# A change to a kernel

A Trainium2 kernel in raw Bass. Each change is traced through the code before it is run; then its result is given, and at the end why.

## The reference

~~~python
import numpy as np
import jax
import jax.numpy as jnp
def _softmax(x, axis=-1):
    return jax.nn.softmax(x, axis=axis)
def _gelu(x):
    return jax.nn.gelu(x, approximate=True)
def _silu(x):
    return jax.nn.silu(x)
def _sigmoid(x):
    return jax.nn.sigmoid(x)
def _layernorm(x, axis=-1, eps=1e-05):
    m = jnp.mean(x, axis=axis, keepdims=True)
    v = jnp.var(x, axis=axis, keepdims=True)
    return (x - m) / jnp.sqrt(v + eps)
def _scatter_add(tgt, idx, src, axis=0):
    return tgt.at[idx].add(src)
def _segment_sum(src, seg, n):
    return jax.ops.segment_sum(src, seg, n)
kernel_name = 'mk_rec_standalone_d1_rec_r8_1d18ba'
def setup_inputs(seed: int=0):
    np.random.seed(seed)
    _w = jnp.asarray
    def _rec_inputs():
        import jax
        import jax.numpy as jnp
        _rk = jax.random.key(seed)
        r_X = jax.random.randint(jax.random.fold_in(_rk, 1), (2048, 39), 0, 1000, jnp.int32)
        return r_X
    r_X = _rec_inputs()
    def _L0_rec_setup():
        import jax, jax.numpy as jnp
        import numpy as np
        NUM_FIELDS = 39
        VOCAB_PER_FIELD = 1000
        EMB = 64
        HEADS = 2
        LAYERS = 3
        BATCH = 2048
        FLAT = NUM_FIELDS * EMB
        def _mhsa(x, Wq, Wk, Wv, Wr):
            B, n, D = x.shape
            dh = D // HEADS
            q = (x @ Wq).reshape(B, n, HEADS, dh)
            k = (x @ Wk).reshape(B, n, HEADS, dh)
            v = (x @ Wv).reshape(B, n, HEADS, dh)
            scores = jnp.einsum('bihd,bjhd->bhij', q, k)
            attn = jax.nn.softmax(scores, axis=-1)
            out = jnp.einsum('bhij,bjhd->bihd', attn, v).reshape(B, n, D)
            out = out + x @ Wr
            return jax.nn.relu(out)
        key = jax.random.key(seed)
        ks = jax.random.split(key, 12)
        X = jax.random.randint(ks[0], (BATCH, NUM_FIELDS), 0, VOCAB_PER_FIELD, dtype=jnp.int64 if jax.config.jax_enable_x64 else jnp.int32)
        emb_table = jax.random.normal(ks[1], (NUM_FIELDS * VOCAB_PER_FIELD, EMB), jnp.float32) * 0.05
        WQ = jax.random.normal(ks[2], (LAYERS, EMB, EMB), jnp.float32) * 0.05
        WK = jax.random.normal(ks[3], (LAYERS, EMB, EMB), jnp.float32) * 0.05
        WV = jax.random.normal(ks[4], (LAYERS, EMB, EMB), jnp.float32) * 0.05
        WR = jax.random.normal(ks[5], (LAYERS, EMB, EMB), jnp.float32) * 0.05
        W1 = jax.random.normal(ks[6], (FLAT, 512), jnp.float32) * 0.02
        b1 = jnp.zeros((512,), jnp.float32)
        W2 = jax.random.normal(ks[7], (512, 256), jnp.float32) * 0.02
        b2 = jnp.zeros((256,), jnp.float32)
        W3 = jax.random.normal(ks[8], (256, 1), jnp.float32) * 0.02
        b3 = jnp.zeros((1,), jnp.float32)
        Wlin = jax.random.normal(ks[9], (FLAT, 1), jnp.float32) * 0.02
        return {'X': X, 'emb_table': emb_table, 'WQ': WQ, 'WK': WK, 'WV': WV, 'WR': WR, 'W1': W1, 'b1': b1, 'W2': W2, 'b2': b2, 'W3': W3, 'b3': b3, 'Wlin': Wlin}
    _L0_rec_all = _L0_rec_setup()
    _L0_rec_in = {k: v for k, v in _L0_rec_all.items() if k in ('emb_table', 'WQ', 'WK', 'WV', 'WR', 'W1', 'b1', 'W2', 'b2', 'W3', 'b3', 'Wlin')}
    del _L0_rec_all
    return {'r_X': r_X, 'L0_rec_emb_table': _L0_rec_in['emb_table'], 'L0_rec_WQ': _L0_rec_in['WQ'], 'L0_rec_WK': _L0_rec_in['WK'], 'L0_rec_WV': _L0_rec_in['WV'], 'L0_rec_WR': _L0_rec_in['WR'], 'L0_rec_W1': _L0_rec_in['W1'], 'L0_rec_b1': _L0_rec_in['b1'], 'L0_rec_W2': _L0_rec_in['W2'], 'L0_rec_b2': _L0_rec_in['b2'], 'L0_rec_W3': _L0_rec_in['W3'], 'L0_rec_b3': _L0_rec_in['b3'], 'L0_rec_Wlin': _L0_rec_in['Wlin']}
def reference(r_X, L0_rec_emb_table, L0_rec_WQ, L0_rec_WK, L0_rec_WV, L0_rec_WR, L0_rec_W1, L0_rec_b1, L0_rec_W2, L0_rec_b2, L0_rec_W3, L0_rec_b3, L0_rec_Wlin):
    import jax
    import jax.numpy as jnp
    def _L0_rec_ref(X, emb_table, WQ, WK, WV, WR, W1, b1, W2, b2, W3, b3, Wlin):
        import jax, jax.numpy as jnp
        import numpy as np
        NUM_FIELDS = 39
        VOCAB_PER_FIELD = 1000
        EMB = 64
        HEADS = 2
        LAYERS = 3
        BATCH = 2048
        FLAT = NUM_FIELDS * EMB
        def _mhsa(x, Wq, Wk, Wv, Wr):
            B, n, D = x.shape
            dh = D // HEADS
            q = (x @ Wq).reshape(B, n, HEADS, dh)
            k = (x @ Wk).reshape(B, n, HEADS, dh)
            v = (x @ Wv).reshape(B, n, HEADS, dh)
            scores = jnp.einsum('bihd,bjhd->bhij', q, k)
            attn = jax.nn.softmax(scores, axis=-1)
            out = jnp.einsum('bhij,bjhd->bihd', attn, v).reshape(B, n, D)
            out = out + x @ Wr
            return jax.nn.relu(out)
        offsets = jnp.arange(NUM_FIELDS, dtype=X.dtype) * VOCAB_PER_FIELD
        embed_x = emb_table[X + offsets[None, :]]
        att = embed_x
        for i in range(LAYERS):
            att = _mhsa(att, WQ[i], WK[i], WV[i], WR[i])
        B = att.shape[0]
        att_output = jax.nn.relu(att.reshape(B, FLAT) @ Wlin)
        h = embed_x.reshape(B, FLAT)
        h = jax.nn.relu(h @ W1 + b1)
        h = jax.nn.relu(h @ W2 + b2)
        dnn_output = jax.nn.relu(h @ W3 + b3)
        return jax.nn.sigmoid(att_output + dnn_output)
    y = _L0_rec_ref(r_X, L0_rec_emb_table, L0_rec_WQ, L0_rec_WK, L0_rec_WV, L0_rec_WR, L0_rec_W1, L0_rec_b1, L0_rec_W2, L0_rec_b2, L0_rec_W3, L0_rec_b3, L0_rec_Wlin)
    return y
_drawn_inputs = setup_inputs
def setup_inputs(seed=0):
    import zlib
    import numpy as np
    out = dict(_drawn_inputs(seed))
    spreads = {'L0_rec_b1': (0.0, 0.8), 'L0_rec_b2': (0.0, 0.8)}
    factors = {'L0_rec_emb_table': 8.0,
     'L0_rec_WQ': 8.0,
     'L0_rec_WK': 8.0,
     'L0_rec_WV': 8.0,
     'L0_rec_WR': 8.0,
     'L0_rec_W1': 8.0,
     'L0_rec_W2': 8.0,
     'L0_rec_W3': 8.0,
     'L0_rec_Wlin': 8.0}
    for name, (base, spread) in spreads.items():
        noise = np.random.default_rng([zlib.crc32(name.encode()), seed]).standard_normal(out[name].shape)
        drawn = base * np.exp(spread * noise) if base else spread * noise
        out[name] = jnp.asarray(drawn.astype(out[name].dtype))
    for name, factor in factors.items():
        out[name] = (out[name] * factor).astype(out[name].dtype)
    return out
~~~

## The kernel

This version passes the check below. Lines that stand in the diff are not repeated here, as marked.

~~~python
from contextlib import ExitStack
import concourse.bass as bass
from concourse import mybir
F32 = mybir.dt.float32
F32R = mybir.dt.float32r
I32 = mybir.dt.int32
ALU = mybir.AluOpType
ACTF = mybir.ActivationFunctionType
AX = mybir.AxisListType
def autoint(nc, X, table, WQ, WK, WV, WR, W1, b1, W2, b2, W3, b3, Wlin, out):
    BATCH, F = X.shape
    VOCAB = table.shape[0] // F
    D = table.shape[1]
    L = WQ.shape[0]
    H = 2
    DH = D // H
    N1, N2 = W1.shape[1], W2.shape[1]
    TB = 128
    TILES = BATCH // TB
    NP = TB // 2
    UP = 4
    C = UP * F
    UL = NP // UP
    NU = L * UL
    SL = 4
    GROUPS = NU // SL
    XC = NP * F
    FC = (F + 1) // 2
    LASTW = (F - 2 * (FC - 1)) * D
# ... lines 30 to 35 stand in the diff
    with ctx:
        def sb(name, shape, dt=F32):
            return ctx.enter_context(nc.sbuf_tensor(name, shape, dt))
        def bank(name):
            return ctx.enter_context(nc.psum_tensor(name, [128, W], F32))
# ... lines 41 to 54 stand in the diff
        b1_b = sb("b1_b", [128, N1])
        b2_b = sb("b2_b", [128, N2])
        w3_b = sb("w3_b", [128, N2])
        b3_b = sb("b3_b", [128, 1])
        wl_in = sb("wl_in", [F, 2, D])
        wl = sb("wl", [128, F])
        idx_in = sb("idx_in", [128, TILES, F], I32)
        f_off = sb("f_off", [128, F], I32)
        idx = sb("idx", [128, TILES * F], I32)
        idx_t = sb("idx_t", [128, F], I32)
# ... lines 65 to 80 stand in the diff
        h1T = sb("h1T", [128, KC, 128])
        h2 = sb("h2", [128, N2])
        h2w = sb("h2w", [128, N2])
        dnn = sb("dnn", [128, TILES])
        att_o = sb("att_o", [128, TILES])
# ... lines 86 to 94 stand in the diff
        pre_pool = sem("pre_pool")
        pre_dve = sem("pre_dve")
        pre_pe = sem("pre_pe")
        weights_ready = sem("weights_ready")
        idx_ready = sem("idx_ready")
        gathered = sem("gathered")
        tr_ps = sem("tr_ps")
        embT_ready = sem("embT_ready")
        l1_ps = sem("l1_ps")
        h1_ready = sem("h1_ready")
# ... lines 105 to 110 stand in the diff
        red_done = sem("red_done")
        dchain = sem("dchain")
# ... lines 113 to 120 stand in the diff
        t_ps = sem("t_ps")
        m_ready = sem("m_ready")
        mt_ps = sem("mt_ps")
        hi_ready = sem("hi_ready")
        mhl_ready = sem("mhl_ready")
        e_ps = sem("e_ps")
        p_ready = sem("p_ready")
        o_ps = sem("o_ps")
        rden_ready = sem("rden_ready")
        att_ready = sem("att_ready")
        pre_ready = sem("pre_ready")
        x_new = sem("x_new")
        fin_pe = sem("fin_pe")
        fin_dve = sem("fin_dve")
        fin_act = sem("fin_act")
        stored = sem("stored")
        LD_W = 16 * (2 + 2 * L + 2 * L + 2)
        LD_D = 16 * 7
# ... lines 139 to 155 stand in the diff
            sp.dma_start(w_in[:, 0:L, :], WQ.rearrange("l d c -> d l c")).then_inc(ld_w, 16)
            sp.dma_start(w_in[:, L:2 * L, :], WK.rearrange("l d c -> d l c")).then_inc(ld_w, 16)
            sp.wait_ge(pre_pool, 1)
            for l in range(L):
                for e in range(2):
                    lo = 64 * e
                    sp.dma_start(w_all[lo:lo + D, l, 256 + lo:256 + lo + D], WR[l]).then_inc(ld_w, 16)
                    sp.dma_start(w_all[lo:lo + D, l, 384:384 + D], WV[l]).then_inc(ld_w, 16)
            for e in range(2):
                sp.dma_start(wl_in[:, e, :], Wlin.rearrange("(f d) o -> f (d o)", f=F)).then_inc(ld_w, 16)
            sp.dma_start(w1[:, 0:FC - 1, :],
                         W1[0:(FC - 1) * 128, :].rearrange("(c p) n -> p c n", p=128)).then_inc(ld_d, 16)
            sp.dma_start(w1[0:LASTW, FC - 1, :], W1[(FC - 1) * 128:, :]).then_inc(ld_d, 16)
            sp.dma_start(w2[:], W2.rearrange("(c p) n -> p c n", p=128)).then_inc(ld_d, 16)
            sp.dma_start(b1_b[:], b1[None, :].to_broadcast([128, N1])).then_inc(ld_d, 16)
            sp.dma_start(b2_b[:], b2[None, :].to_broadcast([128, N2])).then_inc(ld_d, 16)
            sp.dma_start(w3_b[:], W3.rearrange("n o -> o n").to_broadcast([128, N2])).then_inc(ld_d, 16)
            sp.dma_start(b3_b[:], b3[None, :].to_broadcast([128, 1])).then_inc(ld_d, 16)
            sp.wait_ge(fin_act, 1)
            sp.dma_start(out.rearrange("(t p) o -> t (p o)", p=128), y_out[:]).then_inc(stored, 16)
            sp.wait_ge(stored, 16)
        @block.gpsimd
        def _(pool):
            nc.gpsimd.memset(w_all[:], 0.0).then_inc(pre_pool, 1)
            nc.gpsimd.iota(f_off[:], pattern=[[VOCAB, F]], base=0, channel_multiplier=0).then_inc(pre_pool, 1)
            nc.gpsimd.memset(ident[:], 0.0).then_inc(pre_pool, 1)
            nc.gpsimd.memset(sel_f[:], 0.0).then_inc(pre_pool, 1)
# ... lines 183 to 193 stand in the diff
                        out=emb[:, f * D:(f + 1) * D], out_offset=None, in_=table,
                        in_offset=bass.IndirectOffsetOnAxis(ap=idx_t[:, f:f + 1], axis=0),
                    ).then_inc(gathered, 16)
            pool.wait_ge(idx_ready, 1)
            nc.gpsimd.tensor_copy(idx_t[:], idx[:, 0:F]).then_inc(idx_copied, 1)
            pool.wait_ge(idx_copied, 1)
            gather()
            def lin(tile):
                pool.wait_ge(x_new, tile * NU + NU)
                nc.gpsimd.tensor_tensor(prod[:], xs[:, L * XC:(L + 1) * XC].rearrange("p (n f) -> p n f", f=F),
                                        wl[:, None, :].to_broadcast([128, NP, F]), ALU.mult).then_inc(lin_free, 1)
            with pool.Fori(0, TILES - 1) as tile:
                pool.wait_ge(tr_ps, (tile + 1) * NB)
                nc.gpsimd.tensor_copy(idx_t[:], idx[:, bass.ds((tile + 1) * F, F)]).then_inc(idx_copied, 1)
                pool.wait_ge(idx_copied, tile + 2)
                pool.sem_inc(pool_passed, 1)
                gather()
                lin(tile)
            lin(TILES - 1)
        @block.tensor
        def _(pe):
            pe.wait_ge(pre_pool, 5)
            pe.wait_ge(ld_w, LD_W)
            for k in range(2 * L):
                nc.tensor.transpose(Yb[0:D, k * D:(k + 1) * D], w_in[:, k, :], ident[0:D, 0:D])
            nc.tensor.transpose(Tb[0:128, 0:F], wl_in[:].rearrange("f e d -> f (e d)"),
                                ident[0:F, 0:F]).then_inc(pre_pe, 1)
            pe.wait_ge(pre_dve, 1)
# ... lines 222 to 228 stand in the diff
            def embed(tile):
                pe.wait_ge(gathered, (tile + 1) * (16 * F))
                for k in range(NB):
                    if k >= 3:
                        pe.wait_ge(embT_ready, tile * NB + (k - 2))
                    for c in range(BK):
                        n = k * BK + c
                        w = LASTW if n == FC - 1 else 128
                        last = nc.tensor.transpose(TRB[k % 3][0:w, c * 128:(c + 1) * 128],
                                                   emb[:, n * 128:n * 128 + w], ident[:])
                    last.then_inc(tr_ps, 1)
                pe.wait_ge(h_free, tile + 1)
                pe.wait_ge(embT_ready, (tile + 1) * NB)
                for n in range(FC):
# ... lines 243 to 318 stand in the diff
                        for k in range(KC):
                            t = nc.tensor.matmul(Hb[:, 0:N2], h1T[:, k, :], w2[:, k, :], start=(k == 0), stop=(k == KC - 1))
                        t.then_inc(l2_ps, 1)
                each_group(pe, tile, step, last)
            pe.wait_ge(weights_ready, 1)
            pe.wait_ge(ld_d, LD_D)
            with pe.Fori(0, TILES) as tile:
                tile_body(tile)
            pe.wait_ge(red_done, TILES)
            for t in range(TILES):
# ... lines 329 to 364 stand in the diff
                    src = TRB[k % 3]
# ... lines 366 to 394 stand in the diff
            dve.wait_ge(pre_pe, 2)
            for e in range(2):
                lo = 64 * e
# ... lines 398 to 404 stand in the diff
                n = GROUPS // L
                last = nc.vector.tensor_copy(w_grp[:, l * n:(l + 1) * n, :],
                                             w_all[:, l:l + 1, :].to_broadcast([128, n, 512]))
# ... lines 408 to 441 stand in the diff
                                            AX.X, ALU.max).then_inc(m_ready, 1)
            with dve.Fori(0, TILES) as tile:
                for k in range(NB):
                    dve.wait_ge(embT_ready, tile * NB + (k + 1))
                    for e in range(2):
                        for odd in range(2):
                            n = BK - 1 if odd and k == NB - 1 else BK
                            src = embT[64 * odd:64 * odd + D, k * BK:k * BK + n, NP * e:NP * (e + 1)]
# ... lines 450 to 457 stand in the diff
                    if s == 1:
                        dve.wait_ge(l2_ps, tile + 1)
                        nc.vector.tensor_tensor(h2[:], Hb[:, 0:N2], b2_b[:], ALU.add).then_inc(h_free, 1)
# ... lines 461 to 467 stand in the diff
                nc.vector.tensor_reduce(red[:, bass.ds(tile * NP, NP)], prod[:], AX.X, ALU.add).then_inc(red_done, 1)
            dve.wait_ge(fin_pe, 1)
            nc.vector.tensor_scalar(att_o[:], Yb[:, 0:TILES], 0.0, None, ALU.max)
            nc.vector.tensor_scalar(dnn_o[:], dnn[:], b3_b[:, 0:1], 0.0, ALU.add, ALU.max).then_inc(fin_dve, 1)
            dve.wait_ge(fin_dve, 1)
            nc.vector.tensor_tensor(tot[:], att_o[:], dnn_o[:], ALU.add).then_inc(fin_dve, 1)
_INS = ["r_X", "L0_rec_emb_table", "L0_rec_WQ", "L0_rec_WK", "L0_rec_WV", "L0_rec_WR", "L0_rec_W1", "L0_rec_b1",
        "L0_rec_W2", "L0_rec_b2", "L0_rec_W3", "L0_rec_b3", "L0_rec_Wlin"]
def kernel(**inputs):
    import numpy as np
    import concourse.bacc as bacc
    from concourse.bass_utils import run_bass_kernel_spmd
    nc = bacc.Bacc("TRN2", target_bir_lowering=False, num_devices=1)
    arrays, args = {}, []
    for name in _INS:
        a = np.ascontiguousarray(inputs[name])
        arrays[name] = a
        args.append(nc.dram_tensor(name, a.shape, mybir.dt.from_np(a.dtype), kind="ExternalInput").ap())
    out = nc.dram_tensor("y", (inputs["r_X"].shape[0], 1), F32, kind="ExternalOutput").ap()
    autoint(nc, *args, out)
    r = run_bass_kernel_spmd(nc, [arrays], core_ids=[0])
    return r.results[0]["y"]
~~~

## The check

Each version is built for the chip and then run in the instruction-level simulator with its race detector on. The run must end, and the outputs must be finite and agree with the reference within bounds. A version can fail by a data race, a semaphore race, a deadlock, NaN or inf, wrong values, a read of memory that it has not written, or a refusal by the build. The simulator fills memory that was never written with NaN and refuses most reads of bytes that still belong to an earlier tile.

## Change 1, to the kernel above

~~~diff
--- before.py
+++ after.py
@@ -30,6 +30,7 @@
     BK = 4
     NB = FC // BK
     HF = H * F
+    KR = 64 + F
     W = 512
     KC = N1 // 128
     ctx = ExitStack()
@@ -41,14 +42,15 @@
         def sem(name):
             return ctx.enter_context(nc.semaphore(name))
         ident = sb("ident", [128, 128])
-        ones = sb("ones", [128, DH])
-        sel_f = sb("sel_f", [40, UP, 2, 64])
-        sel = sb("sel", [40, UP * 128], F32R)
+        ones = sb("ones", [128, 2, DH])
+        ones_c = sb("ones_c", [128, 1])
+        sel_f = sb("sel_f", [40, UP, KR])
+        sel = sb("sel", [40, UP * KR], F32R)
         w_in = sb("w_in", [D, 2 * L, D])
         wT = sb("wT", [D, 2 * L, D])
         w_all = sb("w_all", [128, L, 4 * 128])
         w_grp = sb("w_grp", [128, GROUPS, 4 * 128])
-        w_yv = sb("w_yv", [128, 2 * 128 + D])
+        w_y = sb("w_y", [128, 2 * 128])
         w_r = sb("w_r", [128, 128])
         w1 = sb("w1", [128, FC, N1])
         w2 = sb("w2", [128, KC, N2])
@@ -65,16 +67,16 @@
         emb = sb("emb", [128, F * D])
         embT = sb("embT", [128, FC, TB])
         xs = sb("xs", [128, (L + 1) * XC])
-        x_slot = sb("x_slot", [128, SL, UP, 64])
-        y_sb = sb("y_sb", [128, 2, UP, H, F])
+        x_bd = sb("x_bd", [128, 2, UP, KR])
+        yv = sb("yv", [128, 2, UP, HF + D])
         v_sb = sb("v_sb", [128, SL, UP, D])
-        s_sb = sb("s_sb", [128, 2, UP, HF])
-        p_sb = sb("p_sb", [128, 2, UP, H, F])
+        s_sb = sb("s_sb", [KR, 2, UP, HF])
+        p_sb = sb("p_sb", [KR, 2, UP, H, F])
         mx = sb("mx", [HF, 2 * UP])
         mhl = sb("mhl", [40, HF], F32R)
         rden = sb("rden", [128, C])
         att = sb("att", [128, C])
-        pre = sb("pre", [128, 2, C])
+        pre = sb("pre", [128, SL, C])
         prod = sb("prod", [128, NP, F])
         red = sb("red", [128, TILES * NP])
         h1 = sb("h1", [128, N1])
@@ -86,9 +88,17 @@
         dnn_o = sb("dnn_o", [128, TILES])
         tot = sb("tot", [128, TILES])
         y_out = sb("y_out", [TILES, 128])
-        Yb, Vb, Tb, Mb, Ob, Hb = (bank(n) for n in ("Yb", "Vb", "Tb", "Mb", "Ob", "Hb"))
-        Sb = [bank("S0"), bank("S1")]
-        TRB = [Tb, Yb, Vb]
+        Yb, Tb, Ob, Hb = (bank(n) for n in ("Yb", "Tb", "Ob", "Hb"))
+        SV = [ctx.enter_context(nc.psum_tensor(n, [128, 2 * W], F32)) for n in ("SV0", "SV1")]
+        PW = HF + D
+        M0 = W + 2 * PW
+        TRB = [Tb, Yb, SV[0]]
+        def sv_view(slot, rows, lo, hi):
+            return SV[slot][rows, :].rearrange("q (b w) -> q b w", w=W)[:, :, 0:2 * PW].rearrange(
+                "q b (p c) -> q b p c", c=PW)[:, :, :, lo:hi]
+        def sv_at(slot, p, rows, lo, hi):
+            at = (p // 2) * W + (p % 2) * PW
+            return SV[slot][rows, at + lo:at + hi]
         ld_w = sem("ld_w")
         ld_i = sem("ld_i")
         ld_d = sem("ld_d")
@@ -105,6 +115,7 @@
         h1T_ps = sem("h1T_ps")
         h1T_ready = sem("h1T_ready")
         l2_ps = sem("l2_ps")
+        x0_ready = sem("x0_ready")
         h_free = sem("h_free")
         lin_free = sem("lin_free")
         idx_copied = sem("idx_copied")
@@ -113,8 +124,8 @@
         pe_passed = sem("pe_passed")
         pool_passed = sem("pool_passed")
         x_copied = sem("x_copied")
+        w_ready = sem("w_ready")
         y_ps = sem("y_ps")
-        v_ps = sem("v_ps")
         y_ready = sem("y_ready")
         s_ps = sem("s_ps")
         s_ready = sem("s_ready")
@@ -139,17 +150,19 @@
         block = ctx.enter_context(nc.Block())
         def each_group(eng, tile, step, last):
             for s in range(SL):
-                step(tile * NU, 0, s, 0)
+                step(tile, 0, s, 0)
             with eng.Fori(1, GROUPS) as g:
                 for s in range(SL):
-                    step(tile * NU + g * SL, g, s, 1)
+                    step(tile, g, s, 1)
             for s in range(SL):
-                step(tile * NU, None, s, 2)
+                step(tile, None, s, 2)
                 last(s)
+        def w_count(tile, g, k):
+            return (tile * GROUPS + g) * 2 + k
         def has(part, s, k):
             return (part == 0 and s - k >= 0) or part == 1 or (part == 2 and s - k < 0)
-        def count(base, part, s, k):
-            return base + (NU if part == 2 else 0) + s - k + 1
+        def count(tile, g, part, s, k):
+            return tile * NU + (NU if part == 2 else g * SL) + s - k + 1
         @block.sync
         def _(sp):
             sp.dma_start(idx_in[:], X.rearrange("(t p) f -> p t f", p=TB)).then_inc(ld_i, 16)
@@ -183,11 +196,14 @@
             pool.wait_ge(pre_pool, 4)
             nc.gpsimd.affine_select(out=ident[:], in_=ident[:], compare_op=ALU.not_equal, fill=1.0, base=0,
                                     pattern=[[-1, 128]], channel_multiplier=1).then_inc(pre_pool, 1)
-            nc.gpsimd.affine_select(out=sel_f[:, :, :, 0:F], in_=sel_f[:, :, :, 0:F], compare_op=ALU.not_equal, fill=-1.0, base=0,
-                                    pattern=[[-2, UP], [-1, 2], [0, F]], channel_multiplier=1).then_inc(pre_pool, 1)
-            pool.wait_ge(pre_pool, 6)
-            nc.gpsimd.affine_select(out=sel_f[:, :, :, 0:F], in_=sel_f[:, :, :, 0:F], compare_op=ALU.not_equal, fill=-1.0, base=-32,
-                                    pattern=[[-2, UP], [-1, 2], [0, F]], channel_multiplier=1).then_inc(pre_pool, 1)
+            for part, row0 in enumerate((0, 32)):
+                for e in range(2):
+                    cols = sel_f[:, :, 64 * e:64 * e + F]
+                    done = nc.gpsimd.affine_select(out=cols, in_=cols, compare_op=ALU.not_equal, fill=-1.0, base=-row0 - e,
+                                                   pattern=[[-2, UP], [0, F]], channel_multiplier=1)
+                done.then_inc(pre_pool, 1)
+                if part == 0:
+                    pool.wait_ge(pre_pool, 6)
             def gather():
                 for f in range(F):
                     nc.gpsimd.indirect_dma_start(
@@ -222,7 +238,7 @@
             for l in range(L):
                 for h in range(H):
                     for e in range(2):
-                        last = nc.tensor.matmul([Vb, Sb[0]][h][64 * e:64 * e + D, l * D:(l + 1) * D],
+                        last = nc.tensor.matmul([SV[1], SV[0]][h][64 * e:64 * e + D, l * D:(l + 1) * D],
                                                 wT[DH * h:DH * (h + 1), l, :],
                                                 wT[DH * h:DH * (h + 1), L + l, :], start=True, stop=True)
             last.then_inc(pre_pe, 1)
@@ -243,76 +259,77 @@
                     w = LASTW if n == FC - 1 else 128
                     last = nc.tensor.matmul(Hb[:], embT[0:w, n, :], w1[0:w, n, :], start=(n == 0), stop=(n == FC - 1))
                 last.then_inc(l1_ps, 1)
-            def step(base, g, s, part):
+            def step(tile, g, s, part):
                 def cnt(k):
-                    return count(base, part, s, k)
+                    return count(tile, g, part, s, k)
+                if has(part, s, 3):
+                    pe.wait_ge(p_ready, cnt(3))
+                    pe.sem_inc(pe_passed, 1)
+                elif has(part, s, 1):
+                    pe.wait_ge(y_ready, cnt(1))
+                    pe.sem_inc(pe_passed, 1)
                 if has(part, s, 2):
                     pe.wait_ge(m_ready, cnt(2))
-                    nc.tensor.transpose(Mb[0:2 * UP, 0:HF], mx[:], ident[0:HF, 0:HF]).then_inc(mt_ps, 1)
-                if has(part, s, 3):
-                    pe.wait_ge(p_ready, cnt(3))
-                elif has(part, s, 1):
-                    pe.wait_ge(y_ready, cnt(1))
-                if has(part, s, 3) or has(part, s, 1):
-                    pe.sem_inc(pe_passed, 1)
+                    nc.tensor.transpose(SV[s % 2][0:2 * UP, M0:M0 + HF], mx[:], ident[0:HF, 0:HF]).then_inc(mt_ps, 1)
                 if has(part, s, 1):
-                    S = Sb[(s - 1) % 2]
+                    pe.wait_ge(x_copied, cnt(1))
                     for p in range(UP):
-                        for e in range(2):
-                            lo = 64 * e
-                            last = nc.tensor.matmul(S[lo:lo + 64, p * HF:(p + 1) * HF],
-                                                    x_slot[lo:lo + D, (s - 1) % SL, p, :],
-                                                    y_sb[lo:lo + D, (s - 1) % 2, p, :, :],
-                                                    start=(p == 0), stop=(p == UP - 1), skip_group_check=True)
+                        last = nc.tensor.matmul(sv_at((s - 1) % 2, p, slice(0, KR), 0, PW),
+                                                x_bd[:, (s - 1) % 2, p, :], yv[:, (s - 1) % 2, p, :],
+                                                start=(p % 2 == 0), stop=(p % 2 == 1), skip_group_check=True)
                     last.then_inc(s_ps, 1)
                 if has(part, s, 0):
-                    pe.wait_ge(x_copied, cnt(0))
-                    pe.sem_inc(pe_passed, 1)
-                    for p in range(UP):
-                        for e in range(2):
-                            lo = 64 * e
-                            last = nc.tensor.matmul(Vb[lo:lo + 64, p * D:(p + 1) * D],
-                                                    x_slot[lo:lo + D, s, p, :],
-                                                    w_yv[lo:lo + D, 256:256 + D], start=True, stop=True)
-                    last.then_inc(v_ps, 1)
+                    if s == 0:
+                        pe.wait_ge(w_ready, w_count(tile, g, 1))
                     for h in range(H):
-                        last = nc.tensor.matmul(Yb[:, h * C:(h + 1) * C], w_yv[:, h * 128:(h + 1) * 128],
-                                                x_slot[:, s, :, 0:F], start=True, stop=True)
+                        last = nc.tensor.matmul(Yb[:, h * C:(h + 1) * C], w_y[:, h * 128:(h + 1) * 128],
+                                                xs[:, bass.ds((g * SL + s) * C, C)], start=True, stop=True)
                     last.then_inc(y_ps, 1)
                 if has(part, s, 2):
                     pe.wait_ge(mhl_ready, cnt(2))
                     for p in range(UP):
-                        last = nc.tensor.matmul(Sb[s % 2][:, p * HF:(p + 1) * HF], sel[:, p * 128:(p + 1) * 128],
+                        last = nc.tensor.matmul(sv_at(s % 2, p, slice(0, KR), 0, HF), sel[:, p * KR:(p + 1) * KR],
                                                 mhl[:], start=False, stop=True, skip_group_check=True)
                     last.then_inc(e_ps, 1)
                 if has(part, s, 1):
                     pe.wait_ge(s_ready, cnt(1))
                     for p in range(UP):
-                        last = nc.tensor.transpose(Tb[0:HF, p * 128:(p + 1) * 128], s_sb[:, (s - 1) % 2, p, :], ident[:])
+                        last = nc.tensor.transpose(Tb[0:HF, p * 128:p * 128 + KR], s_sb[:, (s - 1) % 2, p, :],
+                                                   ident[0:KR, 0:KR])
                     last.then_inc(t_ps, 1)
                 if has(part, s, 3):
-                    if has(part, s, 4):
+                    if part == 1 or has(part, s, 4):
                         pe.wait_ge(pre_ready, cnt(4))
-                    nc.tensor.matmul(Ob[:, 2 * C:3 * C], w_r[:], x_slot[:, (s - 3) % SL, :, 0:F], start=True, stop=True)
-                    for kind in range(2):
-                        for p in range(UP):
-                            for e in range(2):
-                                for h in range(H):
-                                    lo, po = 64 * e, 64 * e + DH * h
-                                    left = (v_sb[lo:lo + F, (s - 3) % SL, p, DH * h:DH * (h + 1)] if kind == 0
-                                            else ones[lo:lo + F, :])
-                                    col = kind * C + p * F
-                                    last = nc.tensor.matmul(Ob[po:po + DH, col:col + F], left,
-                                                            p_sb[lo:lo + F, (s - 3) % 2, p, h, :],
-                                                            start=True, stop=True)
+                    if part == 1 and s < 3:
+                        at = (g * SL + (s - 3)) * C
+                    else:
+                        at = ((NU if part == 2 else g * SL) + s - 3) * C
+                    if s == 3 and part < 2:
+                        pe.wait_ge(w_ready, w_count(tile, g, 2))
+                    nc.tensor.matmul(Ob[:, 2 * C:3 * C], w_r[:], xs[:, bass.ds(at, C)], start=True, stop=True)
+                    for e in range(2):
+                        for h in range(H):
+                            po = 64 * e + DH * h
+                            nc.tensor.matmul(Ob[po:po + DH, C:2 * C], ones[0:KR, e, :], p_sb[:, (s - 3) % 2, :, h, :],
+                                             start=True, stop=True)
+                    for p in range(UP):
+                        for e in range(2):
+                            for h in range(H):
+                                lo, po = 64 * e, 64 * e + DH * h
+                                last = nc.tensor.matmul(Ob[po:po + DH, p * F:(p + 1) * F],
+                                                        v_sb[lo:lo + F, (s - 3) % SL, p, DH * h:DH * (h + 1)],
+                                                        p_sb[lo:lo + F, (s - 3) % 2, p, h, :],
+                                                        start=True, stop=True)
                     last.then_inc(o_ps, 1)
             def tile_body(tile):
                 embed(tile)
+                pe.wait_ge(x0_ready, tile + 1)
+                pe.sem_inc(pe_passed, 1)
                 def last(s):
                     if s == 0:
                         pe.wait_ge(h1_ready, tile + 1)
                         for k in range(KC):
-                            t = nc.tensor.transpose(Vb[:, k * 128:(k + 1) * 128], h1[:, k * 128:(k + 1) * 128], ident[:])
+                            t = nc.tensor.transpose(Yb[:, k * 128:(k + 1) * 128], h1[:, k * 128:(k + 1) * 128], ident[:])
                         t.then_inc(h1T_ps, 1)
                     if s == 1:
                         pe.wait_ge(h1T_ready, tile + 1)
@@ -329,36 +346,36 @@
                 for e in range(2):
                     lo = 64 * e
                     last = nc.tensor.matmul(Yb[lo:lo + NP, t:t + 1], red[lo:lo + D, t * NP:(t + 1) * NP],
-                                            ones[lo:lo + D, 0:1], start=True, stop=True)
+                                            ones_c[lo:lo + D, :], start=True, stop=True)
             last.then_inc(fin_pe, 1)
             pe.wait_ge(fin_dve, 2)
-            nc.tensor.transpose(Vb[0:TILES, 0:128], tot[:], ident[:]).then_inc(fin_pe, 1)
+            nc.tensor.transpose(Tb[0:TILES, 0:128], tot[:], ident[:]).then_inc(fin_pe, 1)
         @block.scalar
         def _(act):
-            def step(base, g, s, part):
+            def step(tile, g, s, part):
                 def cnt(k):
-                    return count(base, part, s, k)
+                    return count(tile, g, part, s, k)
                 if has(part, s, 1):
                     act.wait_ge(s_ps, cnt(1))
-                    nc.scalar.copy(s_sb[:, (s - 1) % 2, :, :].rearrange("q p c -> q (p c)"),
-                                   Sb[(s - 1) % 2][:, 0:UP * HF]).then_inc(s_ready, 1)
+                    nc.scalar.copy(s_sb[:, (s - 1) % 2, :, :].rearrange("q (b p) c -> q b p c", p=2),
+                                   sv_view((s - 1) % 2, slice(0, KR), 0, HF)).then_inc(s_ready, 1)
+                    nc.scalar.copy(v_sb[0:KR, (s - 1) % SL, :, :].rearrange("q (b p) c -> q b p c", p=2),
+                                   sv_view((s - 1) % 2, slice(0, KR), HF, PW))
                 if has(part, s, 0):
-                    act.wait_ge(v_ps, cnt(0))
-                    nc.scalar.copy(v_sb[:, s, :, :].rearrange("q p d -> q (p d)"), Vb[:, 0:UP * D])
                     act.wait_ge(y_ps, cnt(0))
-                    nc.scalar.copy(y_sb[:, s % 2, :, :, :].rearrange("q p h f -> q h p f"),
+                    nc.scalar.copy(yv[:, s % 2, :, 0:HF].rearrange("q p (h f) -> q h p f", h=H),
                                    Yb[:, 0:H * C].rearrange("q (h p f) -> q h p f", h=H, p=UP)).then_inc(y_ready, 1)
+                if has(part, s, 2):
+                    act.wait_ge(e_ps, cnt(2))
+                    nc.scalar.activation(p_sb[:, s % 2, :, :, :].rearrange("q (b p) h f -> q b p (h f)", p=2),
+                                         sv_view(s % 2, slice(0, KR), 0, HF), ACTF.Exp).then_inc(p_ready, 1)
                 if has(part, s, 4):
                     act.wait_ge(pre_ready, cnt(4))
                     if part == 1:
                         at = (g * SL + (s - 4 + UL)) * C
                     else:
                         at = ((NU if part == 2 else 0) + s - 4 + UL) * C
-                    nc.scalar.activation(xs[:, bass.ds(at, C)], pre[:, s % 2, :], ACTF.Relu).then_inc(x_new, 1)
-                if has(part, s, 2):
-                    act.wait_ge(e_ps, cnt(2))
-                    nc.scalar.activation(p_sb[:, s % 2, :, :, :].rearrange("q p h f -> q (p h f)"),
-                                         Sb[s % 2][:, 0:UP * HF], ACTF.Exp).then_inc(p_ready, 1)
+                    nc.scalar.activation(xs[:, bass.ds(at, C)], pre[:, s, :], ACTF.Relu).then_inc(x_new, 1)
             with act.Fori(0, TILES) as tile:
                 for k in range(NB):
                     act.wait_ge(tr_ps, tile * NB + (k + 1))
@@ -366,29 +383,33 @@
                     if k == NB - 1:
                         n = BK - 1
                         nc.scalar.copy(embT[:, k * BK:k * BK + n, :].rearrange("q c b -> q (c b)"), src[:, 0:n * 128])
-                        nc.scalar.copy(embT[0:LASTW, k * BK + n, :], src[0:LASTW, n * 128:]).then_inc(embT_ready, 1)
+                        nc.scalar.copy(embT[0:LASTW, k * BK + n, :], src[0:LASTW, n * 128:W]).then_inc(embT_ready, 1)
                     else:
                         nc.scalar.copy(embT[:, k * BK:(k + 1) * BK, :].rearrange("q c b -> q (c b)"),
-                                       src[:]).then_inc(embT_ready, 1)
+                                       src[:, 0:W]).then_inc(embT_ready, 1)
                 act.wait_ge(lin_free, tile + 1)
                 def last(s):
                     if s == 0:
                         act.wait_ge(h1T_ps, tile + 1)
-                        nc.scalar.activation(h1T[:].rearrange("q k b -> q (k b)"), Vb[:], ACTF.Relu).then_inc(h1T_ready, 1)
+                        nc.scalar.activation(h1T[:].rearrange("q k b -> q (k b)"), Yb[:], ACTF.Relu).then_inc(h1T_ready, 1)
                 each_group(act, tile, step, last)
             act.wait_ge(fin_pe, 2)
-            nc.scalar.activation(y_out[:], Vb[0:TILES, 0:128], ACTF.Sigmoid).then_inc(fin_act, 1)
+            nc.scalar.activation(y_out[:], Tb[0:TILES, 0:128], ACTF.Sigmoid).then_inc(fin_act, 1)
         @block.vector
         def _(dve):
-            nc.vector.memset(x_slot[:], 0.0)
+            nc.vector.memset(x_bd[:], 0.0)
             nc.vector.memset(mhl[:].bitcast(F32), 0.0)
-            nc.vector.memset(ones[:], 1.0).then_inc(h_free, 1)
+            nc.vector.memset(ones[:], 0.0).then_inc(h_free, 1)
             dve.wait_ge(h_free, 1)
             dve.wait_ge(ld_i, 16)
             dve.wait_ge(pre_pool, 7)
             nc.vector.tensor_tensor(idx[:].rearrange("q (t f) -> q t f", f=F), idx_in[:],
                                     f_off[:, None, :].to_broadcast([128, TILES, F]), ALU.add).then_inc(idx_ready, 1)
-            nc.vector.tensor_copy(sel[:], sel_f[:].rearrange("q p e j -> q (p e j)")).then_inc(lin_free, 1)
+            nc.vector.memset(ones_c[:], 1.0)
+            for e in range(2):
+                nc.vector.memset(ones[64 * e:64 * e + 32, e, :], 1.0)
+                nc.vector.memset(ones[64 * e + 32:64 * e + F, e, :], 1.0)
+            nc.vector.tensor_copy(sel[:], sel_f[:].rearrange("q p j -> q (p j)")).then_inc(lin_free, 1)
             dve.wait_ge(pre_pe, 1)
             nc.vector.tensor_copy(wl[:], Tb[:, 0:F])
             nc.vector.tensor_copy(wT[:].rearrange("q k d -> q (k d)"), Yb[0:D, 0:2 * L * D]).then_inc(pre_dve, 1)
@@ -398,7 +419,7 @@
                 for h in range(H):
                     last = nc.vector.tensor_copy(
                         w_all[lo:lo + D, :, h * 128 + lo:h * 128 + lo + D],
-                        [Vb, Sb[0]][h][lo:lo + D, 0:L * D].rearrange("q (l d) -> q l d", l=L))
+                        [SV[1], SV[0]][h][lo:lo + D, 0:L * D].rearrange("q (l d) -> q l d", l=L))
             last.then_inc(dchain, 1)
             dve.wait_ge(dchain, 1)
             for l in range(L):
@@ -408,34 +429,39 @@
             last.then_inc(weights_ready, 1)
             dve.wait_ge(weights_ready, 1)
             dve.wait_ge(ld_d, LD_D)
-            def step(base, g, s, part):
+            def step(tile, g, s, part):
                 def cnt(k):
-                    return count(base, part, s, k)
+                    return count(tile, g, part, s, k)
                 if has(part, s, 4):
                     dve.wait_ge(o_ps, cnt(4))
                 if part < 2:
                     if s == 0:
-                        nc.vector.tensor_copy(w_yv[:, 0:256], w_grp[:, bass.ds(g, 1), 0:256].rearrange("q g c -> q (g c)"))
-                        nc.vector.tensor_copy(w_yv[:, 256:256 + D],
-                                              w_grp[:, bass.ds(g, 1), 384:384 + D].rearrange("q g c -> q (g c)"))
+                        nc.vector.tensor_copy(w_y[:], w_grp[:, bass.ds(g, 1), 0:256].rearrange(
+                            "q g c -> q (g c)")).then_inc(w_ready, 1)
                     if s == 3:
-                        nc.vector.tensor_copy(w_r[:], w_grp[:, bass.ds(g, 1), 256:384].rearrange("q g c -> q (g c)"))
-                    at = (g * SL + s) * C
-                    nc.vector.tensor_copy(x_slot[:, s, :, 0:F], xs[:, bass.ds(at, C)].rearrange("q (p f) -> q p f", p=UP)).then_inc(x_copied, 1)
+                        nc.vector.tensor_copy(w_r[:], w_grp[:, bass.ds(g, 1), 256:384].rearrange(
+                            "q g c -> q (g c)")).then_inc(w_ready, 1)
                 if has(part, s, 2):
                     dve.wait_ge(mt_ps, cnt(2))
-                    nc.vector.tensor_copy(mhl[0:2 * UP, :], Mb[0:2 * UP, 0:HF]).then_inc(hi_ready, 1)
+                    nc.vector.tensor_copy(mhl[0:2 * UP, :], SV[s % 2][0:2 * UP, M0:M0 + HF]).then_inc(hi_ready, 1)
+                    dve.wait_ge(hi_ready, cnt(2))
+                    nc.vector.tensor_tensor(mhl[32:32 + 2 * UP, :], SV[s % 2][0:2 * UP, M0:M0 + HF],
+                                            mhl[0:2 * UP, :].bitcast(F32), ALU.subtract).then_inc(mhl_ready, 1)
+                if part < 2:
+                    if s < 2:
+                        nc.vector.tensor_copy(yv[:, s, :, HF:HF + D],
+                                              w_grp[:, bass.ds(g, 1), 384:384 + D].to_broadcast([128, UP, D]))
+                    for e in range(2):
+                        lo = 64 * e
+                        done = nc.vector.tensor_copy(x_bd[lo:lo + D, s % 2, :, lo:lo + F],
+                                                     xs[lo:lo + D, bass.ds((g * SL + s) * C, C)].rearrange("q (p f) -> q p f", p=UP))
+                    done.then_inc(x_copied, 1)
                 if has(part, s, 4):
                     nc.vector.reciprocal(rden[:], Ob[:, C:2 * C]).then_inc(rden_ready, 1)
-                if has(part, s, 2):
-                    dve.wait_ge(hi_ready, cnt(2))
-                    nc.vector.tensor_tensor(mhl[32:32 + 2 * UP, :], Mb[0:2 * UP, 0:HF],
-                                            mhl[0:2 * UP, :].bitcast(F32), ALU.subtract).then_inc(mhl_ready, 1)
-                if has(part, s, 4):
                     dve.wait_ge(rden_ready, cnt(4))
                     nc.vector.tensor_tensor(att[:], Ob[:, 0:C], rden[:], ALU.mult).then_inc(att_ready, 1)
                     dve.wait_ge(att_ready, cnt(4))
-                    nc.vector.tensor_tensor(pre[:, s % 2, :], Ob[:, 2 * C:3 * C], att[:], ALU.add).then_inc(pre_ready, 1)
+                    nc.vector.tensor_tensor(pre[:, s, :], Ob[:, 2 * C:3 * C], att[:], ALU.add).then_inc(pre_ready, 1)
                 if has(part, s, 1):
                     dve.wait_ge(t_ps, cnt(1))
                     nc.vector.tensor_reduce(mx[:], Tb[0:HF, :].rearrange("q (n j) -> q n j", j=64)[:, :, 0:F],
@@ -450,8 +476,8 @@
                             dst = xs[64 * e:64 * e + D, 0:XC].rearrange("q (p f) -> q f p", f=F)
                             f0 = 2 * BK * k + odd
                             last = nc.vector.tensor_copy(dst[:, f0:f0 + 2 * (n - 1) + 1:2, :], src)
-                last.then_inc(dchain, 1)
-                dve.wait_ge(dchain, tile * 3 + 2)
+                last.then_inc(x0_ready, 1)
+                dve.wait_ge(x0_ready, tile + 1)
                 dve.wait_ge(l1_ps, tile + 1)
                 nc.vector.tensor_tensor(h1[:], Hb[:], b1_b[:], ALU.add).then_inc(h1_ready, 1)
                 def last_steps(s):
@@ -461,7 +487,7 @@
                         dve.wait_ge(h_free, tile + 2)
                         nc.vector.scalar_tensor_tensor(out=h2w[:], in0=h2[:], scalar=0.0, in1=w3_b[:],
                                                        op0=ALU.max, op1=ALU.mult).then_inc(dchain, 1)
-                        dve.wait_ge(dchain, tile * 3 + 3)
+                        dve.wait_ge(dchain, tile * 2 + 2)
                         nc.vector.tensor_reduce(dnn[:, bass.ds(tile, 1)], h2w[:], AX.X, ALU.add).then_inc(dchain, 1)
                 each_group(dve, tile, step, last_steps)
                 dve.wait_ge(lin_free, tile + 2)
~~~

### Trace

1. Hunks in order, with F=39, D=64, UP=4, C=156, HF=78, SL=4, NU=48, GROUPS=12, UL=16.
- `KR = 64 + F` = 103.
- `ones` becomes [128,2,32], `ones_c` is new, `sel` has 4×103 columns, `w_yv` becomes `w_y`.
- `x_bd` and `yv` replace `x_slot` and `y_sb`; `s_sb`, `p_sb` get 103 partitions; `pre` gets 4 slots.
- PSUM: Yb, Tb, Ob, Hb and two double-bank tensors SV0, SV1, 8 banks; PW=142, M0=796; `TRB = [Tb, Yb, SV[0]]`.
- Semaphores: `x0_ready`, `w_ready` added, `v_ps` removed.
- `count` takes tile and g; `w_count` is new.
- Pool: four `affine_select` calls build `sel_f`.
- PE setup writes SV[1], SV[0].
- PE step: max transpose into SV at M0, fused score and V matmul, Y read from `xs`, waits moved.
- PE tile body waits `x0_ready`; transposes move to Yb and Tb.
- ACT: copies from `sv_view`, V copy moved, Exp placed before Relu.
- DVE: new memsets, `w_ready` increments, `x_bd` and Wv copies, reordered tail, `dchain` recounted.

2. Numbering. In global step t of a tile (g = t//4, s = t%4), stage k handles unit t−k and `cnt(k)` = tile·48 + t−k+1. Part 2 is t = 48..51. `w_ready` gets two increments per group, so `w_count(tile, g, 1)` is 1 at g=0, 3 at g=1, 23 at g=11, matching the `w_y` copy. `dchain` is 1 after setup, then 2 per tile; the wait `tile * 2 + 2` names the `h2w` instruction.

3. PSUM geometry. p=0,1 occupy columns 0..283 of the first bank, p=2,3 columns 512..795 of the second; the max sits at 796..873, inside the second bank. Each matmul output of 142 columns stays in one bank. `start=(p % 2 == 0)` clears each bank once and p=1,3 overwrite clear columns.

Does the fp32 transpose at M0 clear the bits that the `start=False` sel matmuls need? Unit u's scores are written at step u+1 in SV[u%2]; the transpose at step u+2 goes to the same tensor, partitions 0..7 of the second bank, before the sel matmuls for p=2,3. The Trainium skill, "PSUM — Partial Sum Buffer", states that a `first_mm` write clears bits over the whole bank on the quadrants written, and that only 1- or 2-byte transposes always clear. The flag the builder gives this fp32 transpose is not printed. If it is set, partitions 0..31 of pairs 2,3 are overwritten by −max instead of accumulated, and values go wrong. This stays open as a value fault.

4. Bank ordering on SV. The transpose at step t writes SV[t%2], last read by ACT's score and V copies of unit t−2 in ACT step t−1. PE step t waits `p_ready` ≥ t−2, the Exp of ACT step t−1, which follows those copies in ACT's in-order queue. At t=2 the wait is `y_ready` ≥ 2, the Y copy of ACT step 1, after the V copy of unit 0. DVE's reads at M0 end at `mhl_ready`, which PE awaits before the sel matmuls, and Exp awaits `e_ps`. The score matmul at t into SV[(t−1)%2] follows Exp of unit t−3 by the same `p_ready` wait. These pairs are ordered.

5. `x_bd` slot t%2 and the Wv columns of `yv`. DVE step t overwrites what the score matmul of unit t−2 read in PE step t−1. The DVE has by then waited `t_ps` of unit t−2 in step t−1, and `mt_ps` in step t, both later PE instructions. Closed. Wv of group g is in slot 0 from s=0 and slot 1 from s=1; unit 4g−1 uses slot 1 at step 4g, still holding group g−1's Wv as required. `x_copied` follows both copies. Off-diagonal blocks stay zero from the memset.

6. `w_y`. The copy at step 4g follows `o_ps` ≥ 4g−3, the end of PE step 4g−1, which holds the last Y matmul on the old weights. For g=0 the order comes from `l1_ps` of the new tile. PE waits `w_ready` at s=0.

7. `w_r`. The copy at s=3 of group g≥1 follows `o_ps` for unit 4g−1, the end of PE step 4g+2, last reader of the old `w_r`. At g=0, t=3, no wait applies, but earlier tile reads precede `l1_ps`. PE waits `w_count(tile, g, 2)` before unit 4g. Correct.

8. `xs` read directly by PE. The Y matmul at t=16 reads columns written by ACT's Relu of unit 0 at ACT step 4 (`at` = (t−4+16)·C). PE step 16 has waited `p_ready` ≥ 14, the Exp of ACT step 15, far later than step 4. At t=47 the source is unit 31, written at step 35. DVE's `x_bd` copy inherits the order through `o_ps`. Layer 0 is covered by `x0_ready`.

9. `pre` slot s. DVE step t writes unit t−4; the previous reader is Relu in ACT step t−4. DVE has `o_ps` from PE step t−1, which waited Exp of ACT step t−2, later than that Relu. Ob: PE step t waits `pre_ready` ≥ t−3 before overwriting; at t=3 the previous tile's reads precede `x0_ready`.

10. Yb as target of the `h1` transposes, after part 2 s=0 (t=48). The last reader is ACT's Y copy of unit 47 in ACT step 47; PE step 48 waits `p_ready` ≥ 46, the Exp after it. The next tile's embed into `TRB[1]` follows `h1T_ready`. SV[0] as `TRB[2]` follows Exp of unit 46 through `p_ready` at t=49. Tb as `TRB[0]`: the last reduce of unit 47 precedes `m_ready` ≥ 48, awaited at t=49.

11. Setup neighbours on DVE. `memset(ones[:], 0.0)` is awaited through `h_free` before the 1.0 memsets. Their partition starts are 0, 32, 64, 96. Rows 39..63 of `ones` stay zero, and `p_sb` rows 39..63 hold exp(0), finite, since `x_bd` columns 39..63 and `sel` there are zero. Pool selects within a part touch disjoint columns; `pre_pool` reaches 7, with a wait at 6 between parts. `sel` rows 2p+e and 32+2p+e match `mx` columns n = 2p+e.

12. The max reduce. PE now writes `Tb[0:HF, p * 128:p * 128 + KR]`, columns 0..102 per block; the reduce reads 0..38 and 64..102, all written. The operand `p_sb[:, slot, :, h, :]` gives 156 columns, matching `C:2 * C`. The sel matmul has a float32r stationary with 103 columns, an odd count; the Trainium skill does not say whether that is refused.

13. Deadlock. DVE step t waits `mt_ps` from PE step t, whose earlier waits are `p_ready` (ACT step t−1) and `m_ready` (DVE step t−1). PE's `x_copied` wait names DVE step t−1; `w_ready` precedes the `mt_ps` wait on DVE. PE's `pre_ready` comes in DVE step t ahead of `t_ps`, but PE increments `t_ps` before that wait. No cycle forms.

14. Weighing. No unordered pair, semaphore miscount or cycle is found. The open point is step 3: the transpose into the second score bank between the score group and its accumulation. A plain `nc.tensor.transpose` is a single matmul, and the cited page lists single matmuls as carrying `first_mm`; the simulator follows the written-bits. Then rows 0..31 of pairs 2,3 become exp(−max) for every key, finite but wrong on every schedule. The forecast is wrong values; a refusal of the 103-column float32r operand is the lesser alternative.

Verdict before the run: it gives wrong values (chance of passing: 22 in 100).

### Result

The version produced NaN or inf.

~~~text
NonfiniteError: rden has 2176 nonfinite elements, 10.897435897435898%
~~~

## Trying a fix

Step 3 left this open and step 14 forecast it: the max transpose at `M0` clears quadrant 0 of the bank holding pairs 2 and 3. Rows 0..31 then become exp(-max), which can underflow while rows 32..38 also vanish, or overflow. `rden` inverts such sums; 2176 of 128 x 156 is 68 x 32.

~~~diff
--- before.py
+++ after.py
@@ -271,5 +271,5 @@
                 if has(part, s, 2):
                     pe.wait_ge(m_ready, cnt(2))
-                    nc.tensor.transpose(SV[s % 2][0:2 * UP, M0:M0 + HF], mx[:], ident[0:HF, 0:HF]).then_inc(mt_ps, 1)
+                    nc.tensor.transpose(Tb[0:2 * UP, 0:HF], mx[:], ident[0:HF, 0:HF]).then_inc(mt_ps, 1)
                 if has(part, s, 1):
                     pe.wait_ge(x_copied, cnt(1))
@@ -444,7 +444,7 @@
                 if has(part, s, 2):
                     dve.wait_ge(mt_ps, cnt(2))
-                    nc.vector.tensor_copy(mhl[0:2 * UP, :], SV[s % 2][0:2 * UP, M0:M0 + HF]).then_inc(hi_ready, 1)
+                    nc.vector.tensor_copy(mhl[0:2 * UP, :], Tb[0:2 * UP, 0:HF]).then_inc(hi_ready, 1)
                     dve.wait_ge(hi_ready, cnt(2))
-                    nc.vector.tensor_tensor(mhl[32:32 + 2 * UP, :], SV[s % 2][0:2 * UP, M0:M0 + HF],
+                    nc.vector.tensor_tensor(mhl[32:32 + 2 * UP, :], Tb[0:2 * UP, 0:HF],
                                             mhl[0:2 * UP, :].bitcast(F32), ALU.subtract).then_inc(mhl_ready, 1)
                 if part < 2:
~~~

The score bits now survive until the `sel` matmuls. `Tb` is free in this window: `m_ready` follows the reduce that last read it, and `mhl_ready` follows both reads of the maxima and is awaited before the next `s_sb` transposes or the next tile's embed. Those transposes rewrite every column that the reduce reads. No bank or count is added. The remaining risk is a second fault that the nonfinite values hid, such as a race at a tile boundary. Chance of passing: 84 in 100.

The patched version passed the check.

The run confirms that moving the maxima out of the score bank cures the fault in the simulator; the patched version was not run on a chip. No wait is added: PE already awaited `mhl_ready` before its next writes to `Tb`. `M0` is left unused.

## Why change 1 failed

The Trainium skill, "PSUM — Partial Sum Buffer", gives the deciding rule: a `first_mm` write clears the written-bits of the whole bank on each quadrant written, and a later matmul without it overwrites there. The transpose's flag is not printed; the two runs imply that it is set. The earlier kernel gave this transpose its own bank, `Mb`. By that page, a chip given the same flag would compute these wrong scores without any error.

The trace in hindsight. Step 3 named the mechanism; step 14 chose the wrong symptom: "finite but wrong on every schedule". It assumed finiteness and never followed `p_sb` through the `ones` matmul into the reciprocal. Keys 32..38 keep score − max, so the sum loses its guaranteed term of 1 whenever the max lies in keys 0..31.

The printed inputs showed the range: `emb_table`, `WQ`, `WK`, `WV` and `WR` are scaled by 8, the scores carry no 1/√d factor, and three layers compound. A rough estimate (not run) gives a score spread near 9 in layer 0 and strong growth after it, which can pass the denominator of about exp(−88) where an fp32 reciprocal overflows.

The doubt of step 12, the 103-column float32r operand, was no fault: the patched version keeps it. The counts of step 2 and the bank order of step 4 hold on recount.

To carry over. When a PE write moves into spare columns of a PSUM bank, check whether it falls between a group's first matmul and a later `start=False` matmul on the same bank and quadrant. If the damaged values feed an Exp and a reciprocal, carry the input scale through both before choosing between wrong values and inf.
